# A change to a kernel

A Trainium2 kernel in Tile for eight cores. Each change is traced through the code before it is run; then its result is given, and at the end why.

## The inputs

From the reference program:

~~~python
kernel_name = 'mk_seq_postln_d1_jaxref_r8_f053d9'
~~~

The reference program's inputs, by name, type and shape, before any split over the cores:

~~~text
L0_attn_q: bfloat16 [4, 512, 128]
L0_attn_Wq: bfloat16 [128, 128]
L0_attn_Wk: bfloat16 [128, 128]
L0_attn_Wv: bfloat16 [128, 128]
L0_attn_Wo: bfloat16 [128, 128]
L0_attn_bo: bfloat16 [128]
L0_ffn_Wqkv: bfloat16 [6, 128, 3072]
L0_ffn_q_scale: bfloat16 [6, 64]
L0_ffn_k_scale: bfloat16 [6, 64]
L0_ffn_Wo: bfloat16 [6, 1024, 128]
L0_ffn_ln_g: bfloat16 [6, 128]
L0_ffn_ln_b: bfloat16 [6, 128]
L0_ffn_W1: bfloat16 [6, 128, 682]
L0_ffn_b1: bfloat16 [6, 682]
L0_ffn_W2: bfloat16 [6, 341, 128]
L0_ffn_b2: bfloat16 [6, 128]
~~~

## The kernel

This version passes the check below. Parts that the changes do not touch are left out, as marked.

~~~python
# ... lines 1 to 3 stand in the diff
from concourse import bass, mybir
AF = mybir.ActivationFunctionType
ALU = mybir.AluOpType
AX = mybir.AxisListType
F32 = mybir.dt.float32
BF16 = mybir.dt.bfloat16
BF = ml_dtypes.bfloat16
PSUM = bass.MemoryType.PSUM
NL = 6
# ... lines 13 to 18 left out
def _rotary(n, centre):
# ... lines 20 to 22 left out
    fr = np.concatenate([inv, inv])[:, None] * t[None, :]
# ... lines 24 to 26 left out
    return np.cos(fr), np.sin(fr), sc
# ... lines 28 to 45 left out
def slow_path(tc, ins, out):
# ... lines 47 to 49 left out
    with (
        tc.tile_pool(name="z_c", bufs=1) as cp,
        tc.tile_pool(name="z_w", bufs=1) as wp,
        tc.tile_pool(name="z_t", bufs=1) as sp,
        tc.tile_pool(name="z_p", bufs=1, space=PSUM) as pp,
    ):
        ldc = nc.sync.dma_start
        rot = cp.tile([64, 4, 512], F32, name="z_rot")
        ldc(out=rot[:], in_=cd["s_rot"][:, :, :])
# ... lines 59 to 68 left out
        avg = cp.tile([128, 128], F32, name="z_avg")
        nc.vector.memset(avg[:], 1.0 / 128)
        ones = cp.tile([64, 64], F32, name="z_one")
        nc.vector.memset(ones[:], 1.0)
        eps = cp.tile([128, 1], F32, name="z_eps")
        nc.vector.memset(eps[:], 1e-5)
# ... lines 75 to 77 left out
        x1 = cp.tile([128, 512], F32, name="z_x1")
        xb = cp.tile([128, 512], BF16, name="z_xb")
        xs = cp.tile([128, 512], F32, name="z_xs")
# ... lines 81 to 83 left out
        def psum(i, shape=(128, 512), dt=F32):
            return pp.tile(list(shape), dt, name="z_ps%d" % i)
        def layer_norm(src, dst, g=None, b=None):
            mu = psum(0)
            nc.tensor.matmul(mu[:], avg[:], src[:], start=True, stop=True)
            d = sp.tile([128, 512], F32, name="z_d")
            nc.vector.tensor_tensor(d[:], src[:], mu[:], op=ALU.subtract)
            sq = sp.tile([128, 512], F32, name="z_sq")
            nc.vector.tensor_tensor(sq[:], d[:], d[:], op=ALU.mult)
            var = psum(1)
            nc.tensor.matmul(var[:], avg[:], sq[:], start=True, stop=True)
            r = sp.tile([128, 512], F32, name="z_r")
            nc.scalar.activation(r[:], var[:], AF.Ln, bias=eps[:])
            nc.scalar.activation(r[:], r[:], AF.Exp, scale=-0.5)
            if g is None:
                nc.vector.tensor_tensor(dst[:], d[:], r[:], op=ALU.mult)
            else:
                nc.vector.tensor_tensor(d[:], d[:], r[:], op=ALU.mult)
                nc.vector.tensor_scalar(dst[:], d[:], g, b, op0=ALU.mult, op1=ALU.add)
        def attention(qt, kt, h, dh, tab, coef):
            for a in range(4):
                s_ps = psum(2)
                nc.tensor.matmul(s_ps[:], qt[:, a * 128 : (a + 1) * 128], kt[:], start=True, stop=True)
                s = sp.tile([128, 512], F32, name="z_s")
                nc.vector.scalar_tensor_tensor(s[:], tab[:, a, :], coef, s_ps[:], op0=ALU.mult, op1=ALU.add)
                m = sp.tile([128, 1], F32, name="z_m")
                nc.vector.reduce_max(m[:], s[:], axis=AX.X, negate=True)
                p = sp.tile([128, 512], BF16, name="z_pr")
                l = sp.tile([128, 1], F32, name="z_l")
                nc.scalar.activation(p[:], s[:], AF.Exp, bias=m[:], accum_out=l[:])
                pt_ps = psum(3, (128, 4, 128), BF16)
                for c in range(4):
                    nc.tensor.transpose(pt_ps[:, c, :], p[:, c * 128 : (c + 1) * 128], idb[:])
                pt = sp.tile([128, 4, 128], BF16, name="z_pt")
                nc.vector.tensor_copy(pt[:], pt_ps[:])
                o = psum(4, (128, 64))
                for c in range(4):
                    nc.tensor.matmul(
                        o[:, :dh], pt[:, c, :], v[:, c, h * dh : (h + 1) * dh], start=c == 0, stop=c == 3
# ... lines 123 to 140 left out
        with tc.For_i(0, 4, 1) as b:
# ... lines 142 to 168 left out
            for h in range(16):
                qk = []
                for n in range(2):
                    ps = psum(n)
# ... lines 173 to 181 left out
            with tc.For_i(0, NL, 1) as i:
                lw = lambda n: ins["L0_ffn_" + n]
                wqkv = wp.tile([128, 3072], BF16, name="z_wqkv")
# ... lines 185 to 225 left out
                for h in range(16):
                    qk = []
                    for n in range(2):
                        ps = psum(0)
# ... lines 230 to 233 left out
                        sq = sp.tile([64, 512], F32, name="z_q2")
                        nc.vector.tensor_tensor(sq[:], qr[:], qr[:], op=ALU.mult)
                        ss = psum(1)
# ... lines 237 to 240 left out
                        nc.scalar.activation(r[:], r[:], AF.Exp, scale=-0.5, bias=lnb[:64, :])
                        nc.vector.scalar_tensor_tensor(
                            qr[:], qr[:], vf[:64, 3 + n : 4 + n], r[:], op0=ALU.mult, op1=ALU.mult
                        )
                        pr = psum(7)
                        nc.tensor.matmul(pr[:64, :], perm[:], qr[:], start=True, stop=True)
                        t1 = sp.tile([64, 512], F32, name="z_t1")
                        nc.vector.tensor_tensor(t1[:], pr[:64, :], rot[:, 2 * n + 1, :], op=ALU.mult)
                        nc.vector.tensor_tensor(qr[:], qr[:], rot[:, 2 * n, :], op=ALU.mult)
                        t = sp.tile([64, 512], F32, name="z_qq%d" % n)
                        nc.vector.scalar_tensor_tensor(
                            t[:], qr[:], 1.0, t1[:], op0=ALU.mult, op1=ALU.add
                        )
                        if n == 0:
                            nc.vector.tensor_scalar(t[:], t[:], 8.0, None, op0=ALU.mult)
# ... lines 256 to 258 left out
                nc.vector.tensor_tensor(x[:], y[:], x[:], op=ALU.add)
                shifted(x, xs)
                layer_norm(xs, xb, vf[:, 0:1], vf[:, 1:2])
                hs = []
                for c, (o, n) in enumerate(cs):
                    g_ps = psum(0)
                    nc.tensor.matmul(g_ps[:n, :], w1[:, DI + o : DI + o + n], xb[:], start=True, stop=True)
                    g = sp.tile([128, 512], F32, name="z_g")
                    nc.scalar.activation(g[:n, :], g_ps[:n, :], AF.Gelu, bias=vf[:n, 8 + c : 9 + c])
                    a_ps = psum(1)
                    nc.tensor.matmul(a_ps[:n, :], w1[:, o : o + n], xb[:], start=True, stop=True)
                    hm = sp.tile([128, 512], BF16, name="z_h%d" % c)
                    nc.vector.scalar_tensor_tensor(
                        hm[:n, :], a_ps[:n, :], vf[:n, 5 + c : 6 + c], g[:n, :], op0=ALU.add, op1=ALU.mult
                    )
                    hs.append(hm)
                y2 = psum(6)
                for c, (o, n) in enumerate(cs):
                    nc.tensor.matmul(y2[:], w2[:n, c, :], hs[c][:n, :], start=c == 0, stop=c == 2)
                nc.vector.scalar_tensor_tensor(x[:], y2[:], vf[:, 2:3], x[:], op0=ALU.add, op1=ALU.add)
            nc.vector.tensor_tensor(x[:], x[:], x1[:], op=ALU.add)
            layer_norm(x, xb)
            res = sp.tile([128, 4, 128], BF16, name="z_res")
            for a in range(4):
                t = psum(5, (128, 128), BF16)
                nc.tensor.transpose(t[:], xb[:, a * 128 : (a + 1) * 128], idb[:])
                nc.vector.tensor_copy(res[:, a, :], t[:])
            nc.sync.dma_start(
                out=out[bass.ds(b, 1), :, :].rearrange("o (a p) c -> p (o a) c", p=128), in_=res[:]
# ... lines 288 to 293 left out
def fast_consts():
    i = np.arange(128)
    iden = np.eye(128)
    cm = np.eye(128) - 1.0 / 128
    avg = np.full((128, 128), 1.0 / 128)
# ... lines 299 to 308 left out
    for h in range(16):
        hg, g = divmod(h, 4)
        hi, lo = _hi_lo(_slope8(h))
        r = 32 * g + 8
        for n, v in enumerate((pos, pos, hi, lo, hi, lo)):
            qtab[r + n, hg, :] = v
        for half in range(2):
# ... lines 316 to 319 left out
            for n, v in enumerate((al * hi, al * lo, be, be, ga, ga)):
# ... lines 321 to 323 left out
    oneh = np.zeros((128, 8, 32))
    oneh[:, 0, 8:] = 1.0
    for j in range(8):
        oneh[:, j, j] = 1.0
    for n in range(2):
        for pp in range(4):
            for par in range(2):
                r = 8 * n + 2 * pp + par
                blk[64 * par : 64 * par + 64, 4 * n + pp, r] = 1.0
                for g in range(2):
                    selr[32 * g + r, 4 * n + pp, 64 * par : 64 * par + 64] = 1.0
    perm = np.zeros((128, 128))
    for par in range(2):
        for d in range(32):
            perm[64 * par + d + 32, 64 * par + d] = -1.0
            perm[64 * par + d, 64 * par + d + 32] = 1.0
    c, s, sc = _rotary(290, 145)
    rot = np.stack([np.concatenate([a, a], 0) for a in (c * sc, s * sc, c / sc, s / sc)], 1)
    msk = np.zeros((2, 128, 2, NQ))
    j = np.arange(128)[:, None]
    q = np.arange(NQ)[None, :]
# ... lines 345 to 351 left out
    early = np.concatenate([flat(a) for a in (iden, cm, avg, qtab, diag, np.stack(tt, 1))], 1).astype(BF)
    ind = np.zeros((128, 2, 258))
    for m in (85, 86):
        for c in range(3):
            ind[c, m - 85, c * m : c * m + m] = 1.0
    late = np.concatenate([flat(a) for a in (perm, blk, selr, oneh, rot, ind)], 1).astype(BF)
    half = np.concatenate([ktab.reshape(2, 128, -1), msk.reshape(2, 128, -1)], 2).astype(BF)
# ... lines 359 to 367 stand in the diff
CH = ((0, 128), (128, 128), (256, 85))
SET_LN_EXP = "natural_log_exp_and_others"
def kernel(tc, ins, outs):
    nc = tc.nc
    out = outs[0]
    with tc.tile_pool(name="keep", bufs=1) as keep:
# ... lines 374 to 377 left out
def fast_path(tc, ins, out, keep):
    nc = tc.nc
    V, A, P, T = nc.vector, nc.scalar, nc.gpsimd, nc.tensor
# ... lines 381 to 386 left out
    flag = keep.tile([1, 1], mybir.dt.int32, name="badflag")
    with (
        tc.tile_pool(name="c", bufs=1) as cp,
        tc.tile_pool(name="w", bufs=2) as wp,
        tc.tile_pool(name="t", bufs=2) as sp,
# ... lines 392 to 399 stand in the diff
        bat = pid // 2
        pid_v = nc.vector.partition_id()
        slot = (pid_v // 2) * 2
        xt = cp.tile([128, 4, 128], BF16, name="xt")
        q_in = ins["L0_attn_q"]
        nc.sync.dma_start(
            out=xt[:, 0:2, :], in_=q_in[bass.ds(bat, 1), bass.ds(half * 256, 256), :].rearrange("o (a p) c -> p (o a) c", p=128)
        )
        nc.sync.dma_start(
            out=xt[:, 2:4, :], in_=q_in[bass.ds(bat, 1), bass.ds(256 - half * 256, 256), :].rearrange("o (a p) c -> p (o a) c", p=128)
        )
        wst = cp.tile([128, 4, 128], BF16, name="wst")
        for n, k in enumerate(("Wq", "Wk", "Wv", "Wo")):
# ... lines 413 to 417 left out
        nc.sync.dma_start(out=hc[:], in_=half_d[bass.ds(half, 1), :, :].rearrange("o p c -> p (o c)"))
        fl = cp.tile([128, 1], F32, name="fl")
        nc.sync.dma_start(out=fl[:], in_=flag_d[bass.ds(half, 1), :, :].rearrange("o p c -> p (o c)"))
        late = cp.tile([128, late_np.shape[1]], BF16, name="late")
        nc.sync.dma_start(out=late[:], in_=late_d[:, :])
# ... lines 423 to 425 left out
        nc.sync.dma_start(out=vst[6:12, :], in_=f("ln_b")[:, :])
        nc.sync.dma_start(out=vst[12:18, :], in_=f("b2")[:, :])
        for d in range(2):
            nc.sync.dma_start(out=vst[18:24, 64 * d : 64 * d + 64], in_=f("q_scale")[:, :])
            nc.sync.dma_start(out=vst[24:30, 64 * d : 64 * d + 64], in_=f("k_scale")[:, :])
# ... lines 431 to 437 stand in the diff
            nc.sync.dma_start(out=brow[c : c + 1, :, :, 0:n], in_=bv[:, :, :, o : o + n])
        wqkv, wo, w1, w2 = [], [], [], []
        for l in range(NL):
            a = wp.tile([128, 3072], BF16, name="wqkv")
            nc.sync.dma_start(out=a[:], in_=f("Wqkv")[l])
            b = wp.tile([128, 8, 128], BF16, name="wo")
            nc.sync.dma_start(out=b[:], in_=f("Wo")[l].rearrange("(a p) c -> p a c", p=128))
            c = wp.tile([128, 2, 384], BF16, name="w1")
            P.memset(c[:, :, DI:384], 0.0)
            nc.sync.dma_start(out=c[:, :, 0:DI], in_=f("W1")[l].rearrange("p (s c) -> p s c", s=2))
            d = wp.tile([128, 3, 128], BF16, name="w2")
            nc.sync.dma_start(out=d[:, 0:2, :], in_=f("W2")[l, 0:256, :].rearrange("(a p) c -> p a c", p=128))
            nc.sync.dma_start(out=d[0:85, 2, :], in_=f("W2")[l, 256:341, :])
            wqkv.append(a)
# ... lines 452 to 460 left out
        iden, cm, avg = take(early, 128), take(early, 128), take(early, 128)
        qtab = take(early, 1024, 4)
        diag = take(early, 9 * 128, 9)
        ttab = take(early, 6 * 128, 6)
        e = 0
        perm = take(late, 128)
        blk = take(late, 256, 8)
# ... lines 468 to 473 stand in the diff
        mask = take(hc, 2 * NQ, 2)
        eps = cp.tile([128, 1], F32, name="eps")
        V.memset(eps[:], 1e-5)
        shift0 = cp.tile([128, 1], F32, name="shift0")
# ... lines 478 to 482 left out
        smax = cp.tile([128, NQ], F32, name="smax")
        P.memset(smax[:], 0.0)
        smin = cp.tile([128, NQ], F32, name="smin")
        P.memset(smin[:], 0.0)
# ... lines 487 to 493 stand in the diff
        last_act = [None]
        def ln_exp_table():
            ins_ = A.preload_act_table_set(SET_LN_EXP)
            return ins_
        def copy(eng, o, i):
            if eng is A:
                A.activation(o, i, AF.Copy)
            else:
                eng.tensor_copy(o, i)
        def track(src):
            P.tensor_tensor(smax[0:64, :], smax[0:64, :], src, op=ALU.add)
# ... lines 505 to 511 stand in the diff
            T.matmul(mu[:, :256], avg, xb_[:], start=True, stop=True)
            d = sp.tile([128, 256], F32, name="ln_d")
            V.tensor_tensor(d[:], src, mu[:, :256], op=ALU.subtract)
            sq = sp.tile([128, 256], BF16, name="ln_sq")
            V.tensor_tensor(sq[:], d[:], d[:], op=ALU.mult)
            var = narrow()
            T.matmul(var[:, :256], avg, sq[:], start=True, stop=True)
            r = sp.tile([128, 256], F32, name="ln_r")
            A.activation(r[:], var[:, :256], AF.Ln, bias=eps[:])
            A.activation(r[:], r[:], AF.Exp, scale=-0.5)
            V.tensor_tensor(dst, d[:], r[:], op=ALU.mult)
        with tc.collective(
            replica_groups=[list(range(8))], shared_outs=[t[:] for t in every] + [gath[:]], sems=NL + 1
        ) as cc:
            ln_exp_table()
            tp = narrow()
            tpb = tp[:].bitcast(BF16)
            for a in range(4):
                T.transpose(tpb[:, a * 128 : a * 128 + 128], xt[:, a, :], iden)
# ... lines 531 to 533 left out
            A.activation(x0[:], tpb[:, 0:256], AF.Copy)
            tw = narrow()
            twb = tw[:].bitcast(BF16)
            for a in range(4):
                T.transpose(twb[:, a * 128 : a * 128 + 128], wst[:, a, :], iden)
            wpad = cp.tile([128, 2, 4, 4, 32], BF16, name="wpad")
            P.memset(wpad[:], 0.0)
# ... lines 541 to 547 left out
            tv = narrow()
            tvb = tv[:].bitcast(BF16)
            T.transpose(tvb[:, 0:31], vst[:, :], iden[0:31, 0:31])
            vec = cp.tile([128, 31], F32, name="vec")
            A.activation(vec[:], tvb[:, 0:31], AF.Copy)
# ... lines 553 to 555 left out
            for m in range(2):
                w = wide()
                for s in range(2):
                    T.matmul(w[:, s, :256], wp_of(0, 2 * m + s), xb[:, 0:256], start=True, stop=True)
                V.tensor_tensor(
                    q0[:, 2 * m : 2 * m + 2, :], w[:, :, :256], qtab[:, 2 * m : 2 * m + 2, :], op=ALU.add
                )
            k0 = cp.tile([128, 4, 512], BF16, name="k0")
            for m in range(2):
                w = wide()
                for s in range(2):
                    T.matmul(w[:, s, :], wp_of(1, 2 * m + s), xb[:], start=True, stop=True)
                V.tensor_tensor(k0[:, 2 * m : 2 * m + 2, :], w[:], ktab[:, 2 * m : 2 * m + 2, :], op=ALU.add)
            v0 = cp.tile([128, 4, 16, 9], BF16, name="v0")
            P.memset(v0[:, :, :, 8:9], 1.0)
            vp = narrow()
            for a in range(4):
                T.matmul(
# ... lines 574 to 576 left out
            o0 = pn.tile([128, 2, 16, 16], F32, name="narrow")
            isq = 8**-0.5
            for hg in range(4):
                for gp in range(2):
                    p0 = sp.tile([128, 2, 4, 256], BF16, name="p0")
                    for kp in range(2):
                        w = wide()
                        wv = w[:].rearrange("p s (t q) -> p s t q", t=2)
                        for t in range(2):
                            kt = 2 * kp + t
                            for s in range(2):
                                r = 32 * (2 * gp + s)
                                T.matmul(
# ... lines 590 to 596 left out
                            if kp == 0:
                                for s in range(2):
# ... lines 599 to 603 left out
                                    for n, tb in enumerate(tabs):
                                        T.matmul(
# ... lines 606 to 610 left out
                                            skip_group_check=True,
                                        )
                        A.activation(
                            p0[:, :, 2 * kp : 2 * kp + 2, :].rearrange("p s t q -> p s (t q)"), w[:], AF.Exp, scale=isq, bias=shift0[:]
                        )
                    for s in range(2):
                        h = 4 * hg + 2 * gp + s
                        for qt in range(2):
                            for kt in range(4):
                                T.matmul(
# ... lines 621 to 625 left out
                                    skip_group_check=True,
# ... lines 627 to 636 left out
            V.tensor_tensor(
                a0[:], o0[:, :, :, 0:8], rec0[:].unsqueeze(3).broadcast_to([128, 2, 16, 8]), op=ALU.mult
            )
            ta = narrow()
            tab = ta[:].bitcast(BF16)
            for a in range(2):
                T.transpose(tab[:, a * 128 : a * 128 + 128], a0[:, a, :, :].rearrange("p h d -> p (h d)"), iden)
            at = sp.tile([128, 256], BF16, name="at")
            V.tensor_copy(at[:], tab[:, 0:256])
            y0 = narrow()
            T.matmul(y0[:, :256], wvo[:, 1, :], at[:], start=True, stop=True)
# ... lines 648 to 683 stand in the diff
                for n in range(2):
                    c = 18 + 6 * n + l
                    P.tensor_scalar(d[:, n, 0, :], iden, vec[:, c : c + 1], None, op0=ALU.mult)
                    P.tensor_scalar(d[:, n, 1, :], perm, vec[:, c : c + 1], None, op0=ALU.mult)
# ... lines 688 to 743 stand in the diff
                        )
                rl = st.tile([64, NK], F32, name="rl")[:, :big]
                V.tensor_scalar(rl, ss[0:64, :big], 1e-24, None, op0=ALU.max)
# ... lines 747 to 761 stand in the diff
                                stop=True,
# ... lines 763 to 823 stand in the diff
                            skip_group_check=True,
                        )
                    for pp in range(4):
# ... lines 827 to 845 stand in the diff
                lr = st.tile([64, NQ], F32, name="lr")
# ... lines 847 to 873 stand in the diff
                            stop=True,
# ... lines 875 to 883 stand in the diff
                        y[:, :NQ], wo[l][:, p, :], on[:, b, pp * NQ : pp * NQ + NQ], start=p == 0, stop=p == 7
                    )
                res["y"] = y
            def feed_forward(l, s, res, Xs, nxs, nX):
# ... lines 888 to 928 stand in the diff
                            stop=True,
# ... lines 930 to 943 stand in the diff
                    )
                b2 = vec[:, 12 + l : 13 + l]
                def emit(dst, lo, hi, i0, i1):
                    V.scalar_tensor_tensor(
                        dst, y2[lo:hi, i0 - o : i1 - o], b2[lo:hi, :], Y[lo:hi, i0 - o : i1 - o], op0=ALU.add, op1=ALU.add
                    )
                if l < NL - 1 and s == 2:
# ... lines 951 to 970 stand in the diff
                yield from attention(l, s, kf, res)
                yield from feed_forward(l, s, res, Xs, nxs, nX)
            tail = []
# ... lines 974 to 1004 stand in the diff
            V.tensor_reduce(lim[:, 1:2], smin[:], axis=AX.X, op=ALU.max)
# ... lines 1006 to 1012 stand in the diff
            V.tensor_copy(mine[:, 0:256], tfb[:, 0:256])
            cc.remote_dma_broadcast_einops(gath[:], mine[:], remote_sem=cc.sems[NL], repeat="R p f -> S p R f")
            cc.wait_inc(cc.sems[NL], 16, acquire=[gath[:]])
        ov = out[:, :, :].rearrange("b (h p t) c -> p (b h) (t c)", h=2, p=128)
        nc.sync.dma_start(out=ov[:, 0:4, :], in_=gath[:, 0:4, 0:256])
        nc.scalar.dma_start(out=ov[:, 4:8, :], in_=gath[:, 4:8, 0:256])
        fb = sp.tile([128, 1], F32, name="fb")
# ... lines 1020 to 1026 stand in the diff
~~~

## The check

Each version is built for the chip and then run in the instruction-level simulator with its race detector on. The run must end, and the outputs must be finite and agree with the reference within bounds. A version can fail by a data race, a semaphore race, a deadlock, NaN or inf, wrong values, a read of memory that it has not written, or a refusal by the build. The simulator fills memory that was never written with NaN and refuses most reads of bytes that still belong to an earlier tile. Tile gives a tile its slot at its first write; tiles of one tag take their slots in the order in which the code first writes them, while other ready work may be reordered; a deadlock over slots is found when the kernel is built.

## Change 1, to the kernel above

~~~diff
--- before.py
+++ after.py
@@ -1,3 +1,4 @@
+import contextlib
 import math
 import ml_dtypes
 import numpy as np
@@ -359,9 +360,11 @@
     flag = np.stack([np.zeros((128, 1)), np.ones((128, 1))]).astype(np.float32)
     return early, late, half, flag, lnb.astype(np.float32)
 NQ, NK = 87, 119
-STAGES, SKEW = 12, 1
+SKEW = 2
+SQ = (("PP", "PP"), ("PP", "VV"), ("PP", "AA"))
 ET = mybir.EngineType
-MANUAL = {ET.Activation}
+WARM = (1, 1, 1, 1, 1)
+MANUAL = {ET.PE, ET.Activation, ET.DVE}
 OWN = (2, 1, 2)
 WIN = (0, 86, 171)
 KCH = ((0, 86), (86, 171), (171, 290))
@@ -392,8 +395,7 @@
         tc.tile_pool(name="s", bufs=3) as st,
         tc.tile_pool(name="m", bufs=2) as mt,
         tc.tile_pool(name="m3", bufs=3) as m3,
-        tc.tile_pool(name="psw", bufs=3, space=PSUM) as pw,
-        tc.tile_pool(name="psn", bufs=2, space=PSUM) as pn,
+        contextlib.ExitStack() as psum,
     ):
         pid = nc.sync.partition_id()
         half = pid % 2
@@ -431,7 +433,7 @@
         nc.sync.dma_start(out=vst[30:31, :], in_=ins["L0_attn_bo"][:].rearrange("(o c) -> o c", o=1))
         lnb = cp.tile([128, 1], F32, name="lnb")
         nc.sync.dma_start(out=lnb[:], in_=lnb_d[:, :])
-        brow = cp.tile([3, NL, 2, 128], BF16, name="brow")
+        brow = cp.tile([128, NL, 2, 128], BF16, name="brow")
         P.memset(brow[:], 0.0)
         bv = f("b1")[:, :].rearrange("(o l) (s c) -> o l s c", o=1, s=2)
         for c, (o, n) in enumerate(CH):
@@ -468,6 +470,7 @@
         selr = take(late, 1024, 8)
         oneh = take(late, 256, 8)
         rot = take(late, 4 * 290, 4)
+        rot_flat = late[:, e - 4 * 290 : e]
         ind = take(late, 516, 2)
         e = 0
         ktab = take(hc, 2048, 4)
@@ -487,7 +490,11 @@
         bad = cp.tile([128, 4], F32, name="bad")
         every = [cp.tile([128, 8, 34], BF16, name="every%d" % l) for l in range(NL)]
         gath = cp.tile([128, 8, 258], BF16, name="gath")
-        def wide(name="wide"):
+        ps = contextlib.ExitStack()
+        psum.enter_context(ps)
+        pw = ps.enter_context(tc.tile_pool(name="psw", bufs=3, space=PSUM))
+        pn = ps.enter_context(tc.tile_pool(name="psn", bufs=2, space=PSUM))
+        def wide():
             return pw.tile([128, 2, 512], F32, name="wide")
         def narrow():
             return pn.tile([128, 512], F32, name="narrow")
@@ -505,7 +512,7 @@
             low = st.tile([64, NQ], F32, name="low")
             P.tensor_scalar(low[:], src, 2.0**-34, None, op0=ALU.is_lt)
             P.tensor_tensor(smin[0:64, :], smin[0:64, :], low[:], op=ALU.add)
-        def plain_ln(src, dst):
+        def plain_ln(src, dst, narrow):
             xb_ = sp.tile([128, 256], BF16, name="ln_xb")
             V.tensor_copy(xb_[:], src)
             mu = narrow()
@@ -648,36 +655,34 @@
             xp = sp.tile([128, 256], F32, name="xp")
             V.scalar_tensor_tensor(xp[:], y0[:, :256], vec[:, 30:31], x0[:], op0=ALU.add, op1=ALU.add)
             x1 = cp.tile([128, 256], F32, name="x1")
-            plain_ln(xp[:], x1[:])
+            plain_ln(xp[:], x1[:], narrow)
+            ps.close()
+            pb = psum.enter_context(tc.tile_pool(name="psb", bufs=8, space=PSUM))
+            def bank():
+                return pb.tile([128, 512], F32, name="bank")
+            def small():
+                return pb.tile([128, 512], F32, name="bank")
             def layer_tiles():
-                xs = [st.tile([128, NK], BF16, name="xs%d" % s) for s in range(3)]
-                X = [st.tile([128, NQ], F32, name="X%d" % s) for s in range(3)]
-                P.memset(xs[0][64:128, 0:1], 0.0)
+                xs = st.tile([128, 300], BF16, name="xs")
+                X = st.tile([128, 258], F32, name="X")
+                P.memset(xs[64:128, 0:1], 0.0)
+                P.memset(xs[:, 290:300], 0.0)
                 return xs, X
-            def halo(l, xs0, X0):
+            def halo(l, xs, X):
                 cc.wait_inc(cc.sems[l], 16, acquire=[every[l][:]])
-                hal = st.tile([128, 34], F32, name="hal")
-                V.tensor_scalar(
-                    hal[:], every[l][:, bass.ds(slot, 1), :].rearrange("p o f -> p (o f)"), fl[:], None, op0=ALU.mult
-                )
-                V.tensor_copy(xs0[0:64, 0:34], hal[0:64, :])
-                V.tensor_copy(xs0[64:128, 1:35], hal[64:128, :])
-                P.tensor_copy(X0[:, 0:2], hal[:, 32:34])
+                src = every[l][:, bass.ds(slot, 1), :].rearrange("p o f -> p (o f)")
+                V.tensor_scalar(xs[0:64, 0:34], src[0:64, :], fl[0:64, :], None, op0=ALU.mult)
+                V.tensor_scalar(xs[64:128, 1:35], src[64:128, :], fl[64:128, :], None, op0=ALU.mult)
+                V.tensor_scalar(X[:, 0:2], src[:, 32:34], fl[:], None, op0=ALU.mult)
             def send(l, snd):
                 cc.remote_dma_broadcast_einops(every[l][:], snd, remote_sem=cc.sems[l], repeat="R p f -> S p R f")
             snd = st.tile([128, 34], BF16, name="snd")
             V.tensor_copy(snd[:], x1[:, 222:256])
             send(0, snd[:])
             xs, X = layer_tiles()
-            V.tensor_copy(xs[0][0:64, 34:119], x1[0:64, 0:85])
-            V.tensor_copy(xs[0][64:128, 35:119], x1[64:128, 0:84])
-            V.tensor_copy(xs[1][0:64, :], x1[0:64, 52:171])
-            V.tensor_copy(xs[1][64:128, :], x1[64:128, 51:170])
-            V.tensor_copy(xs[2][0:64, :], x1[0:64, 137:256])
-            V.tensor_copy(xs[2][64:128, :], x1[64:128, 136:255])
-            P.tensor_copy(X[0][:, 2:87], x1[:, 0:85])
-            P.tensor_copy(X[1][:], x1[:, 84:171])
-            P.tensor_copy(X[2][:], x1[:, 169:256])
+            V.tensor_copy(xs[0:64, 34:290], x1[0:64, :])
+            V.tensor_copy(xs[64:128, 35:290], x1[64:128, 0:255])
+            P.tensor_copy(X[:, 2:258], x1[:])
             dds = []
             for l in range(NL):
                 d = cp.tile([128, 2, 2, 128], BF16, name="dd%d" % l)
@@ -688,56 +693,69 @@
                 dds.append(d)
             def cols(name, n):
                 size = {"raw0": 8 * NQ, "sq0": 8 * NQ, "u0": 16 * NQ, "rsb0": 8 * NQ}.get(name, 16 * NK if name == "u1" else 8 * NK)
-                return (m3 if name[0] in "us" else mt).tile([128, size], BF16, name=name)[:, :n]
+                return (m3 if name[0] in "us" or name[1] == "a" else mt).tile([128, size], BF16, name=name)[:, :n]
+            def warm(t, n):
+                for _ in range(n):
+                    T.matmul(t, iden, rot_flat[:, 0:512], start=True, stop=True, skip_group_check=True)
             def qk_stage(l, s, xw, kf, res):
                 dd = dds[l]
                 c0, c1 = KCH[s]
                 span = (
-                    (0, 32, NQ, WIN[s] + 32),
-                    (1, c0 - WIN[s], c1 - c0, c0),
+                    (32, NQ, WIN[s] + 32),
+                    (c0 - WIN[s], c1 - c0, c0),
                 )
                 order = (1, 0) if s == 2 else (0, 1)
                 big = max(NQ, c1 - c0)
                 us, sqs = {}, {}
-                for k, n in enumerate(order):
-                    _, x0_, nt, rc0 = span[n]
-                    w = wide()
-                    for p in range(8):
-                        b, pp = divmod(p, 4)
-                        T.matmul(
-                            w[:, b, pp * nt : pp * nt + nt],
-                            wqkv[l][:, n * 1024 + p * 128 : n * 1024 + p * 128 + 128],
-                            xw[:, x0_ : x0_ + nt],
-                            start=True,
-                            stop=True,
-                        )
+                for n in order:
+                    x0_, nt, rc0 = span[n]
                     raw = cols("raw%d" % n, 8 * nt).rearrange("p (a t) -> p a t", a=8)
-                    A.activation(raw.rearrange("p (b a) t -> p b (a t)", b=2), w[:, :, : 4 * nt], AF.Copy)
-                    sq = cols("sq%d" % n, 8 * nt).rearrange("p (a t) -> p a t", a=8)
-                    u = cols("u%d" % n, 16 * nt).rearrange("p (c a t) -> p c a t", c=2, a=8)
-                    if n == 0:
-                        P.tensor_tensor(sq, raw, raw, op=ALU.mult)
-                    else:
-                        V.tensor_tensor(sq, raw, raw, op=ALU.mult)
-                    for t in range(2):
+                    sqs[n] = cols("sq%d" % n, 8 * nt).rearrange("p (a t) -> p a t", a=8)
+                    us[n] = cols("u%d" % n, 16 * nt).rearrange("p (c a t) -> p c a t", c=2, a=8)
+                    for b in range(2):
+                        w = bank()
+                        bs = slice(4 * b, 4 * b + 4)
+                        for pp in range(4):
+                            p = 4 * b + pp
+                            T.matmul(
+                                w[:, pp * nt : pp * nt + nt],
+                                wqkv[l][:, n * 1024 + p * 128 : n * 1024 + p * 128 + 128],
+                                xw[:, x0_ : x0_ + nt],
+                                start=True,
+                                stop=True,
+                            )
+                        A.activation(raw[:, bs, :].rearrange("p a t -> p (a t)"), w[:, : 4 * nt], AF.Copy)
+                        eng = SQ[s][n][b]
+                        if eng == "A":
+                            A.activation(
+                                sqs[n][:, bs, :].rearrange("p a t -> p (a t)"), w[:, : 4 * nt], AF.Square
+                            )
+                        else:
+                            (P if eng == "P" else V).tensor_tensor(
+                                sqs[n][:, bs, :], raw[:, bs, :], raw[:, bs, :], op=ALU.mult
+                            )
                         V.tensor_tensor(
-                            u[:, t, :, :],
-                            raw,
-                            rot[:, 2 * n + t, rc0 : rc0 + nt].unsqueeze(1).broadcast_to([128, 8, nt]),
+                            us[n][:, :, bs, :],
+                            raw[:, bs, :].unsqueeze(1).broadcast_to([128, 2, 4, nt]),
+                            rot[:, 2 * n : 2 * n + 2, rc0 : rc0 + nt].unsqueeze(2).broadcast_to([128, 2, 4, nt]),
                             op=ALU.mult,
                         )
-                    sqs[n] = sq
-                    us[n] = u
-                    yield
-                ss = narrow()
+                        yield
+                vt = res["vt"] = m3.tile([128, 1024], BF16, name="vt")
+                for b in range(2):
+                    w = bank()
+                    T.matmul(w[:], xw, wqkv[l][:, 2048 + b * 512 : 2560 + b * 512], start=True, stop=True)
+                    copy(A, vt[:, b * 512 : b * 512 + 512], w[:])
+                yield
+                ss = small()
                 for k, n in enumerate(order):
-                    nt = span[n][2]
-                    for p in range(8):
-                        g, pp = divmod(p, 4)
+                    nt = span[n][1]
+                    for pg in range(8):
+                        pp, g = divmod(pg, 2)
                         T.matmul(
                             ss[32 * g : 32 * g + 32, :nt],
                             blk[:, 4 * n + pp, :],
-                            sqs[n][:, p, :],
+                            sqs[n][:, 4 * g + pp, :],
                             start=k == 0 and pp == 0,
                             stop=True,
                             skip_group_check=True,
@@ -747,15 +765,15 @@
                 A.activation(rl, rl, AF.Ln, scale=2.0**20)
                 rb = st.tile([64, NK], BF16, name="rb")[:, :big]
                 A.activation(rb, rl, AF.Exp, scale=-0.5, bias=lnb[0:64, :])
-                res["vt"] = v_stage(l, s, xw)
                 yield
+                qf = res["qf"] = m3.tile([128, 8, NQ], BF16, name="qf")
                 for n in order:
-                    _, x0_, nt, rc0 = span[n]
-                    w = wide()
+                    _, nt, _ = span[n]
+                    ws = [bank(), bank()]
                     for pp in range(4):
                         for g in range(2):
                             T.matmul(
-                                w[:, g, pp * nt : pp * nt + nt],
+                                ws[g][:, pp * nt : pp * nt + nt],
                                 selr[32 * g : 32 * g + 32, 4 * n + pp, :],
                                 rb[32 * g : 32 * g + 32, :nt],
                                 start=True,
@@ -763,61 +781,36 @@
                                 tile_position=(32 * g, 0),
                             )
                     rsb = cols("rsb%d" % n, 8 * nt).rearrange("p (b t) -> p b t", b=2)
-                    A.activation(rsb, w[:, :, : 4 * nt], AF.Copy)
-                    w = wide()
-                    for t in range(2):
-                        for b in range(2):
+                    for b in range(2):
+                        A.activation(rsb[:, b, :], ws[b][:, : 4 * nt], AF.Copy)
+                    for b in range(2):
+                        w = bank()
+                        for t in range(2):
                             T.matmul(
-                                w[:, b, : 4 * nt],
+                                w[:, : 4 * nt],
                                 dd[:, n, t, :],
                                 us[n][:, t, 4 * b : 4 * b + 4, :].rearrange("p a t -> p (a t)"),
                                 start=t == 0,
                                 stop=t == 1,
                             )
-                    if n == 0:
-                        qf = res["qf"] = st.tile([128, 8, nt], BF16, name="qf")
-                        dst = qf[:].rearrange("p (b a) t -> p b a t", b=2)
-                    else:
-                        dst = kf[:, :, c0:c1].rearrange("p (b a) t -> p b a t", b=2)
-                    V.tensor_tensor(
-                        dst,
-                        w[:, :, : 4 * nt].rearrange("p b (a t) -> p b a t", a=4),
-                        rsb.rearrange("p b (a t) -> p b a t", a=4),
-                        op=ALU.mult,
-                    )
-                    yield
-            def v_stage(l, s, xw):
-                vt = m3.tile([128, 1024], BF16, name="vt")
-                w = wide()
-                for b in range(2):
-                    T.matmul(
-                        w[0:NK, b, :], xw[:], wqkv[l][:, 2048 + b * 512 : 2560 + b * 512], start=True, stop=True
-                    )
-                V.tensor_copy(vt[0:NK, :].rearrange("p (b c) -> p b c", b=2), w[0:NK, :, :])
-                return vt
+                        dst = kf[:, 4 * b : 4 * b + 4, c0:c1] if n else qf[:, 4 * b : 4 * b + 4, :]
+                        V.tensor_tensor(
+                            dst,
+                            w[:, : 4 * nt].rearrange("p (a t) -> p a t", a=4),
+                            rsb[:, b, :].rearrange("p (a t) -> p a t", a=4),
+                            op=ALU.mult,
+                        )
+                        yield
             def attention(l, s, kf, res):
                 qf, vt = res["qf"], res["vt"]
                 pt = m3.tile([128, 2, 2, 4, NQ], BF16, name="pt")
                 mk = mask[:, 0 if s == 0 else 1, :].unsqueeze(1).broadcast_to([128, 4, NQ])
-                sm = narrow()
-                def sums(ph):
-                    for pp in range(4):
-                        for par in range(2):
-                            j = 2 * pp + par
-                            T.matmul(
-                                sm[32 * ph : 32 * ph + 32, :NQ],
-                                oneh[0:NK, j, :],
-                                pt[0:NK, ph, par, pp, :],
-                                start=j == 0,
-                                stop=True,
-                                skip_group_check=True,
-                            )
                 for ph in range(2):
-                    w = wide()
+                    ws = [bank(), bank()]
                     for par in range(2):
                         T.matmul(
-                            w[0:NK, par, : 4 * NQ].rearrange("p (a q) -> p a q", a=4),
-                            iden[:, 0:NK],
+                            ws[par][:, : 4 * NQ].rearrange("p (a q) -> p a q", a=4),
+                            iden,
                             mk,
                             start=True,
                             stop=True,
@@ -827,19 +820,32 @@
                         for par in range(2):
                             r = 64 * par
                             T.matmul(
-                                w[0:NK, par, pp * NQ : pp * NQ + NQ],
-                                kf[r : r + 64, 4 * ph + pp, WIN[s] : WIN[s] + NK],
+                                ws[par][:, pp * NQ : pp * NQ + NQ],
+                                kf[r : r + 64, 4 * ph + pp, WIN[s] : WIN[s] + 128],
                                 qf[r : r + 64, 4 * ph + pp, :],
                                 start=False,
                                 stop=True,
                                 skip_group_check=True,
                                 tile_position=(r, 0),
                             )
-                    A.activation(
-                        pt[0:NK, ph, :, :, :].rearrange("p a b q -> p a (b q)"), w[0:NK, :, : 4 * NQ], AF.Exp
-                    )
+                    for par in range(2):
+                        A.activation(
+                            pt[:, ph, par, :, :].rearrange("p b q -> p (b q)"), ws[par][:, : 4 * NQ], AF.Exp
+                        )
                     yield
-                    sums(ph)
+                sm = small()
+                for pp in range(4):
+                    for par in range(2):
+                        j = 2 * pp + par
+                        for ph in range(2):
+                            T.matmul(
+                                sm[32 * ph : 32 * ph + 32, :NQ],
+                                oneh[:, j, :],
+                                pt[:, ph, par, pp, :],
+                                start=j == 0,
+                                stop=True,
+                                skip_group_check=True,
+                            )
                 smf = st.tile([64, NQ], F32, name="smf")
                 V.tensor_copy(smf[:], sm[0:64, :NQ])
                 track(smf[:])
@@ -847,27 +853,28 @@
                 A.activation(lr[:], smf[:], AF.Ln, scale=2.0**-28)
                 rb = st.tile([64, NQ], BF16, name="rbo")
                 A.activation(rb[:], lr[:], AF.Exp, scale=-1.0, bias=back[0:64, :])
-                o = wide()
-                for p in range(8):
-                    ph, pp = divmod(p, 4)
-                    for par in range(2):
-                        r = 64 * par
-                        T.matmul(
-                            o[r : r + 64, ph, pp * NQ : pp * NQ + NQ],
-                            vt[0:NK, p * 128 + r : p * 128 + r + 64],
-                            pt[0:NK, ph, par, pp, :],
-                            start=True,
-                            stop=True,
-                            skip_group_check=True,
-                        )
                 ob = mt.tile([128, 2, 4 * NQ], BF16, name="ob")
-                A.activation(ob[:], o[:, :, : 4 * NQ], AF.Copy)
-                yield
-                w = wide()
+                for ph in range(2):
+                    o = bank()
+                    for pp in range(4):
+                        p = 4 * ph + pp
+                        for par in range(2):
+                            r = 64 * par
+                            T.matmul(
+                                o[r : r + 64, pp * NQ : pp * NQ + NQ],
+                                vt[:, p * 128 + r : p * 128 + r + 64],
+                                pt[:, ph, par, pp, :],
+                                start=True,
+                                stop=True,
+                                skip_group_check=True,
+                            )
+                    A.activation(ob[:, ph, :], o[:, : 4 * NQ], AF.Copy)
+                    yield
+                ws = [bank(), bank()]
                 for pp in range(4):
                     for g in range(2):
                         T.matmul(
-                            w[:, g, pp * NQ : pp * NQ + NQ],
+                            ws[g][:, pp * NQ : pp * NQ + NQ],
                             selr[32 * g : 32 * g + 32, pp, :],
                             rb[32 * g : 32 * g + 32, :],
                             start=True,
@@ -875,9 +882,10 @@
                             tile_position=(32 * g, 0),
                         )
                 on = mt.tile([128, 2, 4 * NQ], BF16, name="on")
-                V.tensor_tensor(on[:], ob[:], w[:, :, : 4 * NQ], op=ALU.mult)
+                for b in range(2):
+                    V.tensor_tensor(on[:, b, :], ob[:, b, :], ws[b][:, : 4 * NQ], op=ALU.mult)
                 yield
-                y = narrow()
+                y = small()
                 for p in range(8):
                     b, pp = divmod(p, 4)
                     T.matmul(
@@ -888,41 +896,41 @@
                 y = res["y"]
                 o = OWN[s]
                 m = NQ - o
-                ys = st.tile([128, 86], BF16, name="ys")[:, : m]
+                ys = st.tile([128, 86], BF16, name="ys")[:, :m]
                 V.tensor_tensor(ys[0:64, :], y[0:64, o:NQ], Xs[0:64, o:NQ], op=ALU.add)
                 V.tensor_tensor(ys[64:128, :], y[64:128, o - 1 : NQ - 1], Xs[64:128, o - 1 : NQ - 1], op=ALU.add)
-                Y = st.tile([128, 86], F32, name="Y")[:, : m]
-                V.tensor_tensor(Y[:], y[:, o:NQ], Xs[:, o:NQ], op=ALU.add)
                 yield
-                dps = narrow()
+                dps = small()
                 T.matmul(dps[:, :m], cm, ys[:], start=True, stop=True)
-                sq = st.tile([128, 86], BF16, name="fsq")[:, : m]
+                sq = st.tile([128, 86], BF16, name="fsq")[:, :m]
                 A.activation(sq[:], dps[:, :m], AF.Square)
-                yield
-                var = narrow()
-                T.matmul(var[:, :m], avg, sq[:], start=True, stop=True)
-                r = st.tile([128, 86], F32, name="fr")[:, : m]
-                A.activation(r[:], var[:, :m], AF.Ln, bias=eps[:])
-                A.activation(r[:], r[:], AF.Exp, scale=-0.5)
-                xn = st.tile([128, 86], BF16, name="xn")[:, : m]
-                V.tensor_tensor(xn[:], dps[:, :m], r[:], op=ALU.mult)
-                xg = st.tile([128, 86], BF16, name="xg")[:, : m]
-                V.tensor_scalar(xg[:], xn[:], vec[:, l : l + 1], vec[:, 6 + l : 7 + l], op0=ALU.mult, op1=ALU.add)
-                w = wide()
+                ws = [bank(), bank()]
                 for h in (1, 0):
                     T.matmul(
-                        w[:, h, : 3 * m],
-                        brow[0:3, l, h, :],
-                        ind[0:3, m - 85, : 3 * m],
+                        ws[h][:, : 3 * m],
+                        brow[:, l, h, :],
+                        ind[:, m - 85, : 3 * m],
                         start=True,
                         stop=True,
                         skip_group_check=True,
                     )
                 yield
+                var = small()
+                T.matmul(var[:, :m], avg, sq[:], start=True, stop=True)
+                r = st.tile([128, 86], F32, name="fr")[:, :m]
+                A.activation(r[:], var[:, :m], AF.Ln, bias=eps[:])
+                A.activation(r[:], r[:], AF.Exp, scale=-0.5)
+                xn = st.tile([128, 86], BF16, name="xn")[:, :m]
+                V.tensor_tensor(xn[:], dps[:, :m], r[:], op=ALU.mult)
+                xg = st.tile([128, 86], BF16, name="xg")[:, :m]
+                V.tensor_scalar(xg[:], xn[:], vec[:, l : l + 1], vec[:, 6 + l : 7 + l], op0=ALU.mult, op1=ALU.add)
+                Y = st.tile([128, 86], F32, name="Y")[:, :m]
+                V.tensor_tensor(Y[:], y[:, o:NQ], Xs[:, o:NQ], op=ALU.add)
+                yield "gelu"
                 for h in (1, 0):
                     for c in range(3):
                         T.matmul(
-                            w[:, h, c * m : c * m + m],
+                            ws[h][:, c * m : c * m + m],
                             w1[l][:, h, c * 128 : c * 128 + 128],
                             xg[:],
                             start=False,
@@ -930,14 +938,14 @@
                             skip_group_check=True,
                         )
                 gl = st.tile([128, 3 * 86], BF16, name="gl")[:, : 3 * m]
-                last = A.activation(gl[:], w[:, 1, : 3 * m], AF.Gelu)
+                last = A.activation(gl[:], ws[1][:, : 3 * m], AF.Gelu)
                 if s == 0:
                     with tc.issue_after(last.ins):
                         ln_exp_table()
                 hs = st.tile([128, 3 * 86], BF16, name="hs")[:, : 3 * m]
-                V.tensor_tensor(hs[:], w[:, 0, : 3 * m], gl[:], op=ALU.mult)
+                V.tensor_tensor(hs[:], ws[0][:, : 3 * m], gl[:], op=ALU.mult)
                 yield
-                y2 = narrow()
+                y2 = small()
                 for c, (_, n) in enumerate(CH):
                     T.matmul(
                         y2[:, :m], w2[l][:n, c, :], hs[:n, c * m : c * m + m], start=c == 0, stop=c == 2
@@ -951,20 +959,12 @@
                     snd = st.tile([128, 34], BF16, name="snd")
                     emit(snd[:], 0, 128, 53, 87)
                     send(l + 1, snd[:])
-                Xn = nX[s]
-                emit(Xn[:, o:NQ], 0, 128, o, NQ)
-                if l == NL - 1:
-                    return
-                V.tensor_copy(nxs[s][0:64, 32 + o : NK], Xn[0:64, o:NQ])
-                V.tensor_copy(nxs[s][64:128, 33 + o : NK], Xn[64:128, o : NQ - 1])
-                if s == 0:
-                    P.tensor_copy(nxs[1][0:64, 0:33], Xn[0:64, 54:87])
-                    P.tensor_copy(nxs[1][64:128, 0:34], Xn[64:128, 53:87])
-                    P.tensor_copy(nX[1][:, 0:1], Xn[:, 86:87])
-                if s == 1:
-                    P.tensor_copy(nxs[2][0:64, 0:34], Xn[0:64, 53:87])
-                    P.tensor_copy(nxs[2][64:128, 0:35], Xn[64:128, 52:87])
-                    P.tensor_copy(nX[2][:, 0:2], Xn[:, 85:87])
+                w0 = WIN[s]
+                if l < NL - 1:
+                    emit(nxs[0:64, w0 + 32 + o : w0 + NK], 0, 64, o, NQ)
+                    emit(nxs[64:128, w0 + 33 + o : w0 + NK + 1], 64, 128, o, NQ)
+                yield
+                emit(nX[:, w0 + o : w0 + NQ], 0, 128, o, NQ)
             def stream(l, s, xw, Xs, kf, nxs, nX):
                 res = {}
                 yield from qk_stage(l, s, xw, kf, res)
@@ -974,31 +974,36 @@
             with tc.manual_schedule(engines=MANUAL):
                 for l in range(NL):
                     nxs, nX = layer_tiles()
-                    kf = mt.tile([128, 8, 290], BF16, name="kf")
-                    run = [stream(l, s, xs[s], X[s], kf, nxs, nX) for s in (2, 1, 0)]
-                    for t in range(STAGES + 2 * SKEW):
+                    kf = mt.tile([128, 8, 300], BF16, name="kf")
+                    P.memset(kf[:, :, 290:300], 0.0)
+                    run = [
+                        stream(l, s, xs[:, WIN[s] : WIN[s] + 128], X[:, WIN[s] : WIN[s] + NQ], kf, nxs, nX)
+                        for s in (2, 1, 0)
+                    ]
+                    live = [True] * 3
+                    t = 0
+                    while any(live):
                         if t == 2 * SKEW:
-                            halo(l, xs[0], X[0])
+                            halo(l, xs, X)
                         for i, r in enumerate(run):
-                            if 0 <= t - SKEW * i < STAGES:
-                                next(r)
+                            if live[i] and t >= SKEW * i and next(r) == "gelu":
+                                live[i] = False
                         for r in tail:
                             next(r, None)
                         tail = []
+                        t += 1
                     for r in run:
                         next(r)
-                    next(run[0], None)
-                    next(run[1], None)
-                    tail = [run[2]]
+                    next(run[0])
+                    next(run[1])
+                    tail = [run[0], run[1], run[2], run[2]]
                     xs, X = nxs, nX
                 for r in tail:
                     next(r, None)
             xf = sp.tile([128, 256], F32, name="xf")
-            V.tensor_tensor(xf[:, 0:85], X[0][:, 2:87], x1[:, 0:85], op=ALU.add)
-            V.tensor_tensor(xf[:, 85:171], X[1][:, 1:87], x1[:, 85:171], op=ALU.add)
-            V.tensor_tensor(xf[:, 171:256], X[2][:, 2:87], x1[:, 171:256], op=ALU.add)
+            V.tensor_tensor(xf[:], X[:, 2:258], x1[:], op=ALU.add)
             fin = sp.tile([128, 256], BF16, name="finb")
-            plain_ln(xf[:], fin[:])
+            plain_ln(xf[:], fin[:], bank)
             mine = sp.tile([128, 258], BF16, name="mine")
             lim = sp.tile([128, 2], F32, name="lim")
             V.tensor_reduce(lim[:, 0:1], smax[:], axis=AX.X, op=ALU.max)
@@ -1006,7 +1011,7 @@
             V.tensor_scalar(bad[:, 2:3], lim[:, 0:1], 2.0**90, None, op0=ALU.is_gt)
             V.tensor_scalar(bad[:, 3:4], lim[:, 1:2], 0.5, None, op0=ALU.is_gt)
             V.tensor_tensor(mine[:, 256:258], bad[:, 0:2], bad[:, 2:4], op=ALU.add)
-            tf = narrow()
+            tf = bank()
             tfb = tf[:].bitcast(BF16)
             for a in range(2):
                 T.transpose(tfb[:, a * 128 : a * 128 + 128], fin[:, a::2], iden)
@@ -1020,7 +1025,7 @@
         V.tensor_reduce(fb[:], gath[:, :, 256:258], axis=AX.XY, op=ALU.add)
         fbb = sp.tile([128, 1], BF16, name="fbb")
         V.tensor_copy(fbb[:], fb[:])
-        fp = narrow()
+        fp = bank()
         T.matmul(fp[0:1, 0:1], fbb[:], oneh[:, 0, 0:1], start=True, stop=True)
         V.tensor_copy(flag[:], fp[0:1, 0:1])
     return flag
~~~

### Trace

1. Hunks in order.
 - Imports and constants: SKEW becomes 2, STAGES goes, `SQ` and `WARM` are added, MANUAL becomes PE, Activation and DVE.
 - Pools: PSUM moves to ExitStacks. `psw` (3 slots of 2 banks) and `psn` (2 of 1 bank) open late and close after `plain_ln`; then `psb` opens with `bufs=8`, tag "bank".
 - `brow` grows to 128 partitions; `rot_flat` is added.
 - `layer_tiles`: one `xs` [128,300] and one `X` [128,258] replace three tiles each; `halo` writes slices of them.
 - `qk_stage`: per-bank tiles, a yield per bank, V inside; `v_stage` goes.
 - `attention`: 128 keys instead of NK, per-bank tiles, `sm` after both `ph`.
 - `feed_forward`: `ws` allocated before `var`, `Y` moved after `xg`, a yield of "gelu", emits straight into `nxs` and `nX`.
 - Driver: each stream stops at "gelu" until all have reached it; `kf` [128,8,300]; tail of four steps. The end uses `bank`.

2. PSUM space. The first pools take 3*2 + 2 = 8 banks. `pb.tile([128, 512], F32)` is 2048 bytes per partition, one bank, so `bufs=8` takes all 8. The Trainium skill's PSUM page gives 8 banks of 2 KiB per partition. `ps.close()` comes before `pb` is entered, and `plain_ln(xp[:], x1[:], narrow)` is the last user of the old pools. The sizes fit, with no bank to spare.

3. Does any window pass the end of `xs` or `kf`? s = 2 uses 171 to 298, within 300. At layer 0, lower rows get 0:34 (halo) and 34:290; upper rows get 0:1, 1:35 and 35:290; 290:300 is zeroed. All bytes have writers, since `P.memset(xs[:, 290:300], 0.0)` supplies the end.

4. Later layers: lower emits cover 34:119 (s=0), 119:205 (s=1) and 205:290 (s=2). Upper emits cover 35:120, 120:206 and 206:291. Column 290 of the upper half thus replaces a zero. `kf[:, :, 290:300]` is zeroed separately, so this reaches only V row 119 of window 2. A window query q needs keys up to q + 32, at most 118; the mask rows are in lines left out, so their values for rows 119 to 127 are not shown. The value is finite in any case.

5. Does a read of the next layer come before its emit? At t = 0 only s = 2 starts and its first stage reads 171 to 289. `next(run[0])` and `next(run[1])` have emitted 119 to 290 by then. The emit of s = 0 is the first `run[2]` entry in the tail, at the end of t = 0; s = 1 starts at t = 2 and reads from 86. `halo` runs at t = 4, before s = 0 starts. That order is sound.

6. New operands. `brow[:, l, h, :]` covers 128 partitions, zeroed by `P.memset(brow[:], 0.0)`; `ind` is zeros outside rows 0 to 2. The `us` product has shape [128,2,4,nt] on all sides. `rot_flat` is read only by `warm`, which no printed line calls. `cols` now puts raw in `m3` (`name[1] == "a"`), with rsb still in `mt`. GpSimd squares `raw` in SBUF, not PSUM. None of these is refused by a printed rule.

7. With 8 slots of one tag, how many banks are live? Number a stream's steps by its yields.
 - Steps 0 to 3: one `w` each, freed inside the step.
 - Step 4: two V banks, freed. Step 5: `ss`, freed.
 - Steps 6 to 9: `ws` pair plus `w`, freed.
 - Steps 10 and 11: score pair, freed by the Exp.
 - Step 12: `sm` and `o`; step 13: `o`; step 14: `ws` pair; all freed.
 - Step 15: `y`, which stays live past the yield of `feed_forward`.
 - Step 16: `dps` and `ws = [bank(), bank()]`, written at once by the `brow` matmuls; live at its end are `y`, `dps` and two `ws`, so 4.
 - Step 17: `var = small()`, then `r`, `xn`, `xg`, `Y`, then `yield "gelu"`. Afterwards only the `ws` pair stays live, so 2.

8. Stream i starts at t = 2i. Stream 0 does step 17 at t = 17, stream 1 at t = 19, stream 2 at t = 21. `if live[i] and t >= SKEW * i and next(r) == "gelu": live[i] = False` parks a stream, and nothing moves it until `while any(live)` ends. A parked stream keeps both `ws` banks, because the w1 matmuls, the Gelu and the `hs` product come after that yield.

9. Counts by t.
 - t = 16: stream 0 is at step 16 with 4 live; stream 1 at step 14 takes 2, so 6.
 - t = 18: stream 0 holds 2, stream 1 holds 4 after step 16; stream 2 at step 14 takes 2, so 8.
 - t = 19: stream 1 takes `var` (2 + 4 + 1 = 7), then drops to 2. Stream 2 at step 15 takes `y`: 2 + 2 + 1 = 5.
 - t = 20: stream 2 takes `dps` and its pair: 2 + 2 + 4 = 8.
 - t = 21: `var = small()` is the ninth live tile: three pairs, `y`, `dps` and `var`.

10. Can one of the eight be freed without `var`? `dps` is freed after `V.tensor_tensor(xn[:], dps[:, :m], r[:], op=ALU.mult)`, and `r` is computed from `var`. `y` is freed after `V.tensor_tensor(Y[:], y[:, o:NQ], Xs[:, o:NQ], op=ALU.add)`. By data alone that needs only `y` and `Xs`, but it is written after `xn` and `xg`, and DVE is now in MANUAL, so its queue follows the code and stays behind `xn`. The `ws` pairs are freed after the w1 matmuls, which follow the `var` matmul in PE's order, and PE is in MANUAL too. No slot can come free.

11. Does it matter whether slots come from a free pool or in rotation? A free pool is the kinder case and still has only 8. Does the old layout explain why this passed before? There `Y` stood before `dps`, so `y` was freed early, and streams were not parked with a pair held. With `Y` in its old place the count at t = 21 would be 6 + `dps` + `var` = 8; the moved line is the one too many.

12. Remaining places. `y2` of streams 0 and 1 is held into t = 0 of the next layer for the `nX` emit, 2 banks plus one `w`. The finishing `next(run[i])` calls match the yields, and the tail uses `next(r, None)`. The semaphore count of `halo` is unchanged, 16 on `cc.sems[l]`.

13. Ranking: the ninth bank is needed in the first layer at t = 21, on every schedule that keeps PE and DVE in code order. The masking of rows 119 to 127 is unseen and would matter only later. The forecast is a slot deadlock at build: the `var` matmul waits for a bank whose release waits for that matmul. What could undo it is a manual schedule that lets DVE move `Y` ahead of `xn`.

Verdict before the run: it deadlocks (chance of passing: 7 in 100).

### Result

The version deadlocked.

~~~text
concourse.bass_interp.DeadlockException: Deadlock detected!
Tile w1_177 (needed by I-178, InstMemset from kernel.py::448) is waiting for a slot of tag 'w1' (without tag= or offset=, a tile's tag is its name) of pool 'w' (bufs=2); all of that tag's slots are held by w1_157, w1_167.
Tile w2_180 (needed by I-181, InstDMACopy from kernel.py::451) is waiting for a slot of tag 'w2' (without tag= or offset=, a tile's tag is its name) of pool 'w' (bufs=2); all of that tag's slots are held by w2_160, w2_170.
Tile xs_2920 (needed by I-2922, InstMemset from kernel.py::668) is waiting for a slot of tag 'xs' (without tag= or offset=, a tile's tag is its name) of pool 's' (bufs=3); all of that tag's slots are held by xs_1404, xs_2162, xs_655.
Tile wqkv_183 (needed by I-184, InstDMACopy from kernel.py::444) is waiting for a slot of tag 'wqkv' (without tag= or offset=, a tile's tag is its name) of pool 'w' (bufs=2); all of that tag's slots are held by wqkv_163, wqkv_173.
Tile kf_2924 (needed by I-2925, InstMemset from kernel.py::978) is waiting for a slot of tag 'kf' (without tag= or offset=, a tile's tag is its name) of pool 'm' (bufs=2); all of that tag's slots are held by kf_1408, kf_2166.
Tile bank_1347 (needed by I-1348, InstMatmult from kernel.py::919) is waiting for a slot of tag 'bank' (without tag= or offset=, a tile's tag is its name) of pool 'psb' (bufs=8); all of that tag's slots are held by bank_1207, bank_1208, bank_1299, bank_1300, bank_1327, bank_1339, bank_1343, bank_1344.
Tile wo_185 (needed by I-186, InstDMACopy from kernel.py::446) is waiting for a slot of tag 'wo' (without tag= or offset=, a tile's tag is its name) of pool 'w' (bufs=2); all of that tag's slots are held by wo_165, wo_175.
If the tiles on a line above must be live at the same time, raise bufs= for their tag or give some of them another tag.
Core 0, ins I-179, InstDMACopy from kernel.py::449 deadlocked waiting for instruction I-178, InstMemset from kernel.py::448 to complete in instruction I-179
[cut]
~~~

## Trying a fix

Steps 9 to 11 found it: bank_1347 is `var`; its holders are the pairs 1207/1208, 1299/1300 and 1343/1344, `y` 1327 and `dps` 1339. The repair must release `y` before `var`; restoring `Y` beside `ys` does so without more PSUM or unparking a stream. The message is cut.

~~~diff
--- before.py
+++ after.py
@@ -900,4 +900,6 @@
                 V.tensor_tensor(ys[0:64, :], y[0:64, o:NQ], Xs[0:64, o:NQ], op=ALU.add)
                 V.tensor_tensor(ys[64:128, :], y[64:128, o - 1 : NQ - 1], Xs[64:128, o - 1 : NQ - 1], op=ALU.add)
+                Y = st.tile([128, 86], F32, name="Y")[:, :m]
+                V.tensor_tensor(Y[:], y[:, o:NQ], Xs[:, o:NQ], op=ALU.add)
                 yield
                 dps = small()
@@ -925,6 +927,4 @@
                 xg = st.tile([128, 86], BF16, name="xg")[:, :m]
                 V.tensor_scalar(xg[:], xn[:], vec[:, l : l + 1], vec[:, 6 + l : 7 + l], op0=ALU.mult, op1=ALU.add)
-                Y = st.tile([128, 86], F32, name="Y")[:, :m]
-                V.tensor_tensor(Y[:], y[:, o:NQ], Xs[:, o:NQ], op=ALU.add)
                 yield "gelu"
                 for h in (1, 0):
~~~

At t = 21 the live banks become two parked pairs, the third pair, `dps` and `var`: 2 + 2 + 2 + 1 + 1 = 8. At t = 20 there are 7. The three `Y` tiles live until the `nX` emits and fit `bufs=3`; the next layer's first comes long after. The count has no bank to spare, and the unseen mask rows 119 to 127 could still give wrong values, but nothing printed points that way. Chance of passing: 84 in 100.

The patched version passed the check.

The run confirms that eight banks suffice once `Y` is computed beside `ys`; it was not run on a chip. The patch cures the fault for the check and keeps the merged pool, `SKEW = 2` and `MANUAL`. It gives up the late place of `Y`: DVE computes it before `xn` and `xg` again. By the count, `Y` just before `var = small()` would also do. The try's sentence that the repair must release `y` before `var` is too strong: by the count, taking and filling the `ws` pair only after `xg`, where the original filled its `wide` tile, would also keep the live tiles at eight or fewer; that was not run. The values passed too, but no run tested the mask rows or any other hunk alone.

## Why change 1 failed

The limit of eight slots comes from `bufs=8`, which fills PSUM; the cycle comes from code order. A tile's slot returns only after its last reader, and with DVE and PE in `MANUAL` that reader cannot pass earlier code on its queue. So, with the third `ws` pair filled before `var`, the last reader of at least one holder, such as `y`, has to be written ahead of the readers that wait for `var`.

Before the change `Y` stood before `dps`, and the parked `wide` tiles lay in a pool of their own, `psw`, so they took no slot from `var`, a `narrow` tile.

On a chip. The build stops while the instructions are being ordered, so no program exists and nothing reaches a chip.

The trace in hindsight. The forecast of a slot deadlock was right, and by the true cause. Steps 7 to 10 decided it. `bank_1347` numbered below `xs_1404` settles that this is the first layer.

Step 11 is false in "streams were not parked with a pair held". In the original, 12 calls per stream ended after the `brow` matmuls, so each stream waited holding a two-bank `wide` tile, three in all, with `bufs=3`. PE and DVE were also outside `MANUAL`; whether that was needed is not shown. The same step's count of 8 with `Y` in its old place is borne out: the patched version moves only those lines and passes.

Step 4 left open the values of the mask rows. They lie in lines left out, but the patched version uses them and its outputs agree with the reference within bounds.

To carry over. When PSUM pools merge into one tag and PE and DVE are put under manual order, count the live tiles of every stream at each new tile, including those of parked streams (here the count at the yields never passes 8), and, where a new tile would pass the number of slots, check that the last reader of at least one holder can run without waiting, through data or queue order, for the new tile.
